# A change to a kernel

A Trainium2 kernel in raw Bass. Each change is traced through the code before it is run; then its result is given, and at the end why.

## The inputs

The reference program's inputs, by name, type and shape:

~~~text
L0_attn_a_x: float32 [8, 256, 128]
L0_attn_a_w_qkv: float32 [3072, 128]
L0_attn_a_w_out: float32 [128, 1024]
L0_attn_a_rel_bias: float32 [255, 16]
L0_attn_b_w_kv_down: float32 [128, 128]
L0_attn_b_w_kv_up: float32 [128, 2048]
L0_attn_b_w_q: float32 [128, 1024]
L0_attn_b_w_out: float32 [1024, 128]
L0_ffn_Wr: float32 [128, 8]
L0_ffn_br: float32 [8]
L0_ffn_ln_g: float32 [128]
L0_ffn_ln_b: float32 [128]
L0_ffn_W1: float32 [8, 128, 512]
L0_ffn_b1: float32 [8, 512]
L0_ffn_W2: float32 [8, 512, 128]
L0_ffn_b2: float32 [8, 128]
~~~

## The kernel

This version passes the check below. Parts that the changes do not touch are left out, as marked.

~~~python
from contextlib import ExitStack
import numpy as np
import concourse.bass as bass
from concourse import mybir
F32 = mybir.dt.float32
F32R = mybir.dt.float32r
I32 = mybir.dt.int32
U32 = mybir.dt.uint32
ALU = mybir.AluOpType
ACT = mybir.ActivationFunctionType
AX = mybir.AxisListType.X
NT = 16
NB = 8
NE = 8
NU = 8 * NB
NS = 23
REG = 2048 + 128
XROWS = NE * REG + 7 * 128
NOWHERE = 1 << 20
EPS = 1e-5
BIG = 3.0e38
MASKED = 1.0e30
ROUTED = {1: (0, 4), 3: (4, 8), 5: (8, 12), 6: (12, 14), 7: (14, 16)}
ROUTE_NO = {1: 0, 3: 1, 5: 2, 6: 3, 7: 4}
NR = len(ROUTED)
GROUPS = [(4 * g, min(4 * g + 4, NS)) for g in range(6)]
VALUES = {0: (0, 0), 2: (0, 1)}
for _b in range(NB):
    VALUES |= {8 * _b + 1: (_b, 2), 8 * _b + 3: (_b, 3)}
# ... lines 30 to 35 stand in the diff
    return b if c == 0 and 0 <= b < NB else None
def nrm1_by_dve(u):
    return u > NU - 4
def build(nc, t):
    pe, dve, act, pool, sp = nc.tensor, nc.vector, nc.scalar, nc.gpsimd, nc.sync
    ctx = ExitStack()
    def sem(name):
        return ctx.enter_context(nc.semaphore(name))
    def sb(name, shape, dt=F32, scope=None):
        return (scope or ctx).enter_context(nc.sbuf_tensor(name, shape, dt))
    ps = [ctx.enter_context(nc.psum_tensor(f"ps{i}", [128, 512], F32)) for i in range(8)]
    PT_ = ps[0]
    PS = ps[1:3]
    PP = ps[4:6]
    PO = ps[6]
# ... lines 51 to 60 stand in the diff
    gate = sb("gate", [128, NT])
    posi = sb("posi", [128, NT], I32)
    posf = sb("posf", [128, 4])
    run, runi = sb("run", [128, NE]), sb("runi", [128, NE], I32)
    bas, hot = sb("bas", [128, 4, NE]), sb("hot", [128, 4, NE])
    gmx, cnt = sb("gmx", [128, 4]), sb("cnt", [128, 64])
    padt = sb("padt", [128, 129])
    wqkh, wqkl = sb("wqkh", [128, 2048], F32R), sb("wqkl", [128, 2048], F32R)
    wvh, wvl = sb("wvh", [128, 1024], F32R), sb("wvl", [128, 1024], F32R)
    wo = sb("wo", [128, 8, 256], F32R)
    ident = sb("ident", [128, 128])
    tri = sb("tri", [128, 128])
# ... lines 73 to 87 left out
    base = ExitStack()
    a_ring = [sb(f"ring{i}", [128, 2, 2, 256], scope=base) for i in range(3)]
    a_pt = [sb(f"pt{i}", [128, 2, 512], scope=base) for i in range(2)]
    a_qk = [sb(f"qk{i}", [128, 512], scope=base) for i in range(2)]
    a_v = [sb(f"v{i}", [128, 2, 1024], scope=base) for i in range(2)]
# ... lines 93 to 95 left out
    a_oh = sb("oh", [128, 8, 256], F32R, scope=base)
    a_ol = sb("ol", [128, 8, 256], F32R, scope=base)
    a_xh = sb("xh", [128, 2, 128], scope=base)
    a_ph = sb("ph", [128, 2, 128], scope=base)
    a_oT = sb("oT", [128, 256], scope=base)
    a_pT = sb("pT", [128, 256], scope=base)
    a_xth = [sb(f"xth{i}", [128, 256], F32R, scope=base) for i in range(2)]
    a_xtl = [sb(f"xtl{i}", [128, 256], F32R, scope=base) for i in range(2)]
    a_mn = [sb(f"mn{i}", [128, 4], scope=base) for i in range(3)]
    a_sm = [sb(f"sm{i}", [128, 4], scope=base) for i in range(3)]
    a_rs = [sb(f"rs{i}", [128, 4], scope=base) for i in range(3)]
    s2 = sb("s2", [128, 2, 6], scope=base)
    m2 = sb("m2", [128, 2, 2], scope=base)
    r2 = sb("r2", [128, 2], scope=base)
    b_only = ExitStack()
    a_lth = [sb(f"lth{i}", [128, 256], F32R, scope=b_only) for i in range(2)]
    a_ltl = [sb(f"ltl{i}", [128, 256], F32R, scope=b_only) for i in range(2)]
    b_cm = sb("cm", [128, 256], scope=b_only)
    b_only.close()
    bw = ExitStack()
    bq = sb("bq", [128, 1024], scope=bw)
    bu = sb("bu", [128, 2048], scope=bw)
    bkd = sb("bkd", [128, 128], scope=bw)
    bo = sb("bo", [128, 8, 128], scope=bw)
# ... lines 120 to 126 stand in the diff
    wkn = sb("wkn", [128, 8, 128], scope=pre)
    wvn = sb("wvn", [128, 8, 128], scope=pre)
    pre.close()
# ... lines 130 to 142 stand in the diff
    f_row, f_ri = sb("f_row", [128, NS], scope=fs), sb("f_ri", [128, NS], I32, scope=fs)
# ... lines 144 to 154 stand in the diff
    p_set, p_nrm, p_xn, p_cm = sem("p_set"), sem("p_nrm"), sem("p_xn"), sem("p_cm")
    p_pow0, p_pow1, p_pow2 = sem("p_pow0"), sem("p_pow1"), sem("p_pow2")
# ... lines 157 to 176 stand in the diff
        eng.wait_ge(phase, 5 * n)
    xv = t["x"].rearrange("b (s p) d -> p (b s) d", p=128)
# ... lines 179 to 193 stand in the diff
        ins.then_inc(p_set, 1)
        set_n[0] += 1
        pool.wait_ge(p_set, set_n[0])
        return set_n[0]
    setup(pool.memset(ident[:, :], 0.0))
    k_id = setup(pool.affine_select(out=ident[:, :], in_=ident[:, :], compare_op=ALU.not_equal, fill=1.0,
                                    base=0, pattern=[[-1, 128]], channel_multiplier=1))
    k_h = setup(pool.memset(half[:, :], -0.5))
    setup(pool.memset(ones[:, :], 1.0))
# ... lines 203 to 214 stand in the diff
    k_iota = setup(pool.tensor_scalar(iota_e[:, :], iota_i[:, 0:NE], -1.0, float(NE), ALU.mult, ALU.add))
    setup(pool.memset(padt[:, 0:128], 0.0))
    k_padt = setup(pool.memset(padt[:, 128:129].bitcast(I32), NOWHERE))
    k_tok = setup(pool.iota(xn[:, :, 128:129].bitcast(I32).rearrange("p t a -> p (t a)"), pattern=[[128, NT]], base=0,
                            channel_multiplier=1))
    def bc2(a):
        return a[:, :].rearrange("p (a d) -> p a d", a=1).broadcast_to((128, 2, 128))
    def pool_pow(r, var, done, n):
        pool.wait_ge(var, n)
        pool.tensor_tensor(r[:, :], r[:, :], half[:, 0:2], ALU.pow).then_inc(done, 1)
    def pool_weigh(st, u):
        U = NU * st + u
# ... lines 227 to 229 left out
        for hh in range(1 if nrm1_by_dve(u) else 2):
            for it in range(2):
                w = 128 if causal and it == 0 else 256
                q = slice(2 * hh + it, 2 * hh + it + 1)
                i = pool.tensor_scalar(ring[:, hh, it, 0:w], ring[:, hh, it, 0:w], rs[:, q], 1.0, ALU.mult, ALU.mult)
        i.then_inc(p_nrm, 1)
    def pool_attention(st):
        to_send = []
        def send():
# ... lines 239 to 241 left out
            pool.indirect_dma_start(
                xs_dram, bass.IndirectOffsetOnAxis(ap=posi[:, j:j + 1].bitcast(U32), axis=0), xn[:, j, :], None
            ).then_inc(d_row, 16)
        pool_pow(rstd, v_var0, p_pow0, NB * st + 1)
        for s in range(NU + 12):
# ... lines 247 to 258 left out
            if (b := at(s, 15)) is not None:
# ... lines 260 to 264 left out
                pool.tensor_tensor(xx, xx, bc2(lng), ALU.mult).then_inc(p_set, 1)
                set_n[0] += 1
                pool.wait_ge(p_set, set_n[0])
                pool.tensor_tensor(xx, xx, bc2(lnb), ALU.add).then_inc(p_xn, 1)
# ... lines 269 to 272 left out
    def pool_experts(st):
        pool.wait_ge(v_run, st + 1)
        for e in (2, 5):
            r = pool.value_load(runi[0:1, e:e + 1], min_val=0, max_val=NE * REG)
            pool.dma_start(xs_dram[bass.ds(r, 128), :], padt[:, :]).then_inc(d_pad2, 16)
        for s in range(NS):
            pool.wait_ge(v_fy, NS * st + s + 1)
            pool.indirect_dma_start(
                ys_dram, bass.IndirectOffsetOnAxis(ap=f_xs[:, s, 128:129].bitcast(U32), axis=0), f_ys[:, s, :], None,
                bounds_check=NT * 128 - 1, oob_is_err=False).then_inc(d_ys, 16)
    def pool_program():
# ... lines 284 to 287 left out
        pool.memset(b_cm[:, :], 0.0).then_inc(p_set, 1)
        set_n[0] += 1
        pool.wait_ge(p_set, set_n[0])
        pool.affine_select(out=b_cm[:, :], in_=b_cm[:, :], compare_op=ALU.is_ge, fill=MASKED, base=128,
                           pattern=[[-1, 256]], channel_multiplier=1).then_inc(p_cm, 1)
# ... lines 293 to 296 left out
    def spare(use, done, n):
# ... lines 298 to 302 left out
        return ps[turn[0]]
    def three(out, ah, al, bh, bl, first=True, last=True):
        pe.matmul(out, ah, bh, start=first, stop=False)
        pe.matmul(out, al, bh, start=False, stop=False)
        return pe.matmul(out, ah, bl, start=False, stop=last)
    def tr(out, src):
        return pe.transpose(out, src, ident[:, :])
    def pe_weights(n):
        g, j = divmod(n, 2)
        for c in range(4):
            i = tr(ps[n][:, 128 * c:128 * c + 128], (wqn, wkn)[j][:, 4 * g + c, :])
        i.then_inc(t_m, 1)
    def pe_attention(st):
# ... lines 316 to 318 left out
        def pre_b(b):
            PX = spare(("x", B0 + b), v_x, B0 + b + 1)
            pe.wait_ge(v_xh, B0 + b + 1)
            for j in range(2):
                i = tr(PX[:, 128 * j:128 * j + 128], a_xh[:, j, :])
            i.then_inc(t_x, 1)
        def pre_c(b):
# ... lines 326 to 328 left out
            if b == 0:
                pe.wait_ge(a_kd, 1)
                pe.wait_ge(v_kd, 1)
            three(PX[:, 0:256], kdh[:, :], kdl[:, :], a_xth[b % 2][:, :], a_xtl[b % 2][:, :]).then_inc(t_lat, 1)
# ... lines 333 to 339 left out
        def values(b, n):
# ... lines 341 to 344 left out
            if b == 0:
                pe.wait_ge(a_wv, 3 if st else 2)
                pe.wait_ge(v_wv, 3 if st else 2)
            r = slice(512 * half_, 512 * half_ + 512)
            c = slice(128 * j, 128 * j + 128)
            three(PX[:, :], kH[b % 2][:, c], kL[b % 2][:, c], wvh[:, r], wvl[:, r]).then_inc(t_v, 1)
        def QK(u):
# ... lines 352 to 356 left out
            if u in ((0, 4), (0,))[st]:
                n = (2 + u // 2, 6)[st]
                pe.wait_ge(a_m, n)
                pe.wait_ge(v_m, n)
            if U0 + u:
                pe.wait_ge(a_t, U0 + u)
            r, r2_ = slice(128 * c, 128 * c + 128), slice(1024 + 128 * c, 1024 + 128 * c + 128)
            three(PT_[:, 0:256], wqkh[:, r], wqkl[:, r], a_xth[b % 2][:, :], a_xtl[b % 2][:, :])
            three(PT_[:, 256:512], wqkh[:, r2_], wqkl[:, r2_], kH[b % 2][:, :], kL[b % 2][:, :]).then_inc(t_t, 1)
        def S(u):
            qk = a_qk[u % 2]
            pe.wait_ge(a_t, U0 + u + 1)
            if U0 + u:
                pe.wait_ge(v_mn, 2 * (U0 + u))
            for it in range(2):
                w = 128 if causal and it == 0 else 256
                for hh in range(2):
                    rows = slice(64 * hh, 64 * hh + 64)
# ... lines 375 to 377 left out
        def TR(u):
# ... lines 379 to 382 left out
            for hh in range(2):
                bank = PP[hh]
                if u:
                    pe.wait_ge(v_pt1 if hh else a_pt0, U0 + u)
                for jt in range(2):
                    for it in range(2):
                        if causal and jt > it:
                            continue
                        i = tr(bank[:, 256 * jt + 128 * it:256 * jt + 128 * it + 128],
# ... lines 392 to 408 left out
        def out_weights(b):
            if b == 0:
                pe.wait_ge(a_wo, 3 if st else 2)
                pe.wait_ge(v_wo, 3 if st else 2)
        def out(b):
# ... lines 414 to 417 left out
            for c in range(8):
                i = three(PX[:, 0:256], wo[:, c, 0:128], wo[:, c, 128:256], a_oh[:, c, :], a_ol[:, c, :],
                          first=(c == 0), last=(c == 7))
            i.then_inc(t_out, 1)
        def out_2(b):
            PX = spare(("o2", B0 + b), v_res, NB * st + b + 1)
            pe.wait_ge(a_oTs, 7 * st + b + 1)
            for j in range(2):
                i = tr(PX[:, 128 * j:128 * j + 128], a_oT[:, 128 * j:128 * j + 128])
            i.then_inc(t_o2, 1)
        def out_last(*cs):
            b = NB - 1
            if cs[0] == 0:
                pe.wait_ge(v_mn, 2 * (U0 + NU))
            for c in cs:
                pe.wait_ge(a_o, U0 + 8 * b + c + 1)
                pe.wait_ge(v_o, U0 + 8 * b + c + 1)
                for j in range(2):
                    r = slice(128 * j, 128 * j + 128)
# ... lines 437 to 440 left out
        def post_b(b):
            PX = spare(("p", B0 + b), a_pTs, B0 + b + 1)
            pe.wait_ge(v_ph, B0 + b + 1)
            for j in range(2):
                i = tr(PX[:, 128 * j:128 * j + 128], a_ph[:, j, :])
# ... lines 446 to 454 left out
        def post_d(b):
# ... lines 456 to 460 left out
            if r == 0:
                pe.wait_ge(p_set, k_tri)
# ... lines 463 to 465 left out
        def extra(s):
            if s in (3, 4):
# ... lines 468 to 470 left out
                bank = spare(("wo", g), v_wo, g + 1)
                for j in range(4):
                    i = tr(bank[:, 128 * j:128 * j + 128], won[:, 512 * g + 128 * j:512 * g + 128 * j + 128])
                i.then_inc(t_wo, 1)
        if st == 0:
            pe.wait_ge(p_set, k_id)
# ... lines 477 to 480 left out
        if st == 0:
# ... lines 482 to 485 left out
            for g in range(2):
                for j in range(4):
                    i = tr(ps[4 + g][:, 128 * j:128 * j + 128], wvn[:, 4 * g + j, :])
# ... lines 489 to 509 left out
                out_2(b)
            if 4 <= s < NU + 4:
                PV(s - 4)
            if (b := at(s, 15)) is not None:
                post_b(b)
            if (b := at(s, 16)) is not None:
                post_c(b)
            if (b := at(s, 17)) is not None and b in ROUTED:
                post_d(b)
            if st == 0:
                extra(s)
    def pe_experts(st):
# ... lines 522 to 528 stand in the diff
        i.then_inc(t_fb, 1)
        def XT(g):
            a0, a1 = GROUPS[g]
# ... lines 532 to 590 stand in the diff
        pe_attention(0)
        end_phase(pe, 1)
        pe_experts(0)
        end_phase(pe, 2)
        pe_attention(1)
        end_phase(pe, 3)
        pe_experts(1)
    def act_high(high, src, done, scale=None):
        act.activation(high, src, ACT.Copy, scale=1.0 if scale is None else scale).then_inc(done, 1)
    def w_part(w, n):
        g, j = divmod(n, 2)
        return w[:, 1024 * j + 512 * g:1024 * j + 512 * g + 512]
    def w_scale(n):
        return None if n % 2 else -0.125
    def act_attention(st):
        causal = st == 1
        U0, B0 = NU * st, NB * st
        def pre_b(b):
# ... lines 609 to 616 left out
            act_high(a_xth[b % 2][:, :], ps[bank_of[("x", B0 + b)]][:, 0:256], a_x)
        def pre_c(b):
# ... lines 619 to 622 left out
            act_high(a_lth[b % 2][:, :], ps[bank_of[("l", b)]][:, 0:256], a_l)
        def keep(u):
# ... lines 625 to 628 left out
            act_high(a_oh[:, c, :], PO[:, 0:256], a_o)
        def T(u):
# ... lines 631 to 633 left out
            act.copy(a_qk[u % 2][:, :], PT_[:, :]).then_inc(a_t, 1)
        def values(b, n):
            j, half_ = n // 2, n % 2
            r = slice(512 * half_, 512 * half_ + 512)
# ... lines 638 to 640 left out
            act.copy(a_v[b % 2][:, j, r], ps[bank_of[("v", st, b, n)]][:, :]).then_inc(a_vs, 1)
        def TR(u):
# ... lines 643 to 645 left out
            if causal:
                act.copy(a_pt[u % 2][:, 0, 0:256], PP[0][:, 0:256])
                i = act.copy(a_pt[u % 2][:, 0, 384:512], PP[0][:, 384:512])
            else:
                i = act.copy(a_pt[u % 2][:, 0, :], PP[0][:, :])
            i.then_inc(a_pt0, 1)
        def expo(u):
            ring, mn, sm = a_ring[u % 3], a_mn[u % 3], a_sm[u % 3]
            for hh in range(2):
                act.wait_ge(v_mn, 2 * (U0 + u) + hh + 1)
                if u >= 3 and hh == 0:
                    act.wait_ge(v_rs, U0 + u - 2)
                for it in range(2):
                    w = 128 if causal and it == 0 else 256
                    q = slice(2 * hh + it, 2 * hh + it + 1)
                    i = act.activation(ring[:, hh, it, 0:w], ring[:, hh, it, 0:w], ACT.Exp,
                                       bias=mn[:, q], scale=-1.0, accum_out=sm[:, q])
            i.then_inc(a_ex, 1)
        def out(b):
            act.wait_ge(t_out, 7 * st + b + 1)
            if b:
                act.wait_ge(t_o2, 7 * st + b)
            act.copy(a_oT[:, :], ps[bank_of[("o", B0 + b)]][:, 0:256]).then_inc(a_oTs, 1)
        def post_b(b):
            act.wait_ge(t_pp, B0 + b + 1)
            if b:
                act.wait_ge(t_lg, B0 + b)
            act.copy(a_pT[:, :], ps[bank_of[("p", B0 + b)]][:, 0:256]).then_inc(a_pTs, 1)
        def post_d(b):
            n8 = 8 * (ROUTED[b][1] - ROUTED[b][0])
            r = NR * st + ROUTE_NO[b]
            act.wait_ge(t_cnt, r + 1)
            if r:
# ... lines 679 to 688 stand in the diff
                act_high(wo[:, 4 * g:4 * g + 4, 0:128],
                         ps[bank_of[("wo", g)]][:, :].rearrange("p (c n) -> p c n", c=4), a_wo)
        def products(*ns):
            for n in ns:
                act.wait_ge(t_m, n + 1)
                act_high(w_part(wqkh, n), ps[n][:, :], a_m, scale=w_scale(n))
        if st == 0:
            products(0, 1)
        pre_b(0)
        if st == 0:
            products(2, 3)
            for g in range(2):
                act.wait_ge(t_wv, g + 1)
                act_high(wvh[:, 512 * g:512 * g + 512], ps[4 + g][:, :], a_wv)
# ... lines 703 to 729 left out
    def gather(q, st, tiles):
# ... lines 731 to 733 left out
        where = [(s, q.value_load(f_ri[0:1, s:s + 1], min_val=0, max_val=XROWS - 128)) for s in tiles]
# ... lines 735 to 738 left out
        for s, r in where:
            q.dma_start(f_xs[:, s, :], xs_dram[bass.ds(r, 128), :]).then_inc(d_xs[s // 4], 16)
    def pads(q, st, es):
        q.wait_ge(v_run, st + 1)
        if st == 0:
            q.wait_ge(p_set, k_padt)
        for e in es:
            r = q.value_load(runi[0:1, e:e + 1], min_val=0, max_val=NE * REG)
            q.dma_start(xs_dram[bass.ds(r, 128), :], padt[:, :]).then_inc(d_pad, 16)
    def act_experts(st):
        pads(act, st, (1, 4, 7))
        for g in range(2):
            gather(act, st, [s for s in range(*GROUPS[g]) if s % 2])
        act.wait_ge(t_fb, st + 1)
        act.copy(f_b1[:, :, :], ps[7][:, 0:128].rearrange("p (f s) -> p f s", f=4)[:, :, 0:NS]).then_inc(a_fb, 1)
        def XT(g):
            n = 128 * (GROUPS[g][1] - GROUPS[g][0])
# ... lines 756 to 780 stand in the diff
                act.wait_ge(d_bu, 16)
                act_high(wqkh[:, 1024:2048], bu[:, 0:1024], a_m)
                act_high(wvh[:, :], bu[:, 1024:2048], a_wv)
                act.wait_ge(d_bo, 16)
                act_high(wo[:, :, 0:128], bo[:, :, :], a_wo)
                act.wait_ge(d_bkd, 16)
                act_high(kdh[:, :], bkd[:, :], a_kd)
            if s == 8:
                act.wait_ge(v_gs, st + 1)
                act.activation(f_sub[:, :, :], f_sub[:, :, :], ACT.Exp).then_inc(a_ge, 1)
            if s % 4 == 3 and s // 4 + 2 < 6:
                XT(s // 4 + 2)
# ... lines 793 to 795 left out
    def act_program():
        for j, w in enumerate((wqn, wkn)):
            act.dma_start(w[64:128, :, :], wq3[j, :, 1::2, :]).then_inc(d_wqk, 16)
        act.dma_start(wvn[64:128, :, :], wq3[2, :, 1::2, :]).then_inc(d_wv, 16)
        act.dma_start(a_T[:, 4:16, :], t["bias"][:, 4:16, :]).then_inc(d_T[1], 16)
# ... lines 801 to 808 left out
    def V(ins):
        ins.then_inc(v_c, 1)
        v_n[0] += 1
        dve.wait_ge(v_c, v_n[0])
    def low(low_, src, high, ready, n, done, scale=None):
        dve.wait_ge(ready, n)
        if scale is None:
            dve.tensor_tensor(low_, src, high.bitcast(F32), ALU.subtract).then_inc(done, 1)
        else:
            dve.scalar_tensor_tensor(low_, src, scale, high.bitcast(F32), ALU.mult, ALU.subtract).then_inc(done, 1)
    def norm_a(src, st_, m, r, var):
        dve.bn_stats(st_[:, 0, :], src[:, 0, :])
        V(dve.bn_stats(st_[:, 1, :], src[:, 1, :]))
        dve.bn_aggr(m[:, 0, :], st_[:, 0, :])
        V(dve.bn_aggr(m[:, 1, :], st_[:, 1, :]))
        dve.tensor_scalar(r[:, :], m[:, :, 1], EPS, None, ALU.add).then_inc(var, 1)
    def norm_b(dst, src, m, r, done):
        for j in range(2):
            i = dve.tensor_scalar(dst[:, j, :], src[:, j, :], m[:, j, 0:1], r[:, j:j + 1], ALU.subtract, ALU.mult)
        i.then_inc(done, 1)
    def by_tile(a, n):
        return a.rearrange("p (t e) -> p t e", e=1).broadcast_to((128, n, NE))
    def by_expert(a, n):
        return a.rearrange("p (t e) -> p t e", t=1).broadcast_to((128, n, NE))
    def choose(t0, t1):
        n = t1 - t0
        l, h, g = lg[:, t0:t1, :], hot[:, 0:n, :], gmx[:, 0:n]
        V(dve.tensor_reduce(g, l, AX, ALU.max))
        V(dve.tensor_tensor(h, l, by_tile(g, n), ALU.is_ge))
        V(dve.tensor_tensor(h, h, by_expert(iota_e[:, :], n), ALU.mult))
        V(dve.tensor_reduce(g, h, AX, ALU.max))
        dve.tensor_tensor(h, h, by_tile(g, n), ALU.is_equal).then_inc(v_hot, 1)
    def place(t0, t1, r):
# ... lines 842 to 844 left out
        V(dve.tensor_copy(bas[:, 0, :], run[:, :]))
        for j in range(1, n + 1):
            V(dve.tensor_tensor(bas[:, j, :] if j < n else run[:, :], c[:, 1, j - 1, :], bas[:, j - 1, :], ALU.add))
        b = bas[:, 0:n, :]
        dve.tensor_tensor(b, c[:, 0, :, :], b, ALU.add).then_inc(v_used, 1)
        dve.wait_ge(v_used, r + 1)
        V(dve.tensor_tensor(b, b, hot[:, 0:n, :], ALU.mult))
        V(dve.tensor_reduce(posf[:, 0:n], b, AX, ALU.add))
        dve.tensor_copy(posi[:, t0:t1], posf[:, 0:n]).then_inc(v_pos, 1)
    def start_rows():
        V(dve.tensor_scalar(run[:, :], iota_s[:, 0:NE], float(REG), None, ALU.mult))
    def add(st, j):
        dve.wait_ge(d_yt[j // 4], 16 * (st + 1))
        return dve.scalar_tensor_tensor(x[:, j, :], xn[:, j, 0:128], gate[:, j:j + 1], x[:, j, :], ALU.mult, ALU.add)
    def table(st, h, it):
# ... lines 860 to 864 left out
        return bass.AP(o.tensor, o.offset, [list(o.ap[0]), [4096 - 256 * h - 128, 2], [1, 128]])
    def dve_attention(st):
        causal = st == 1
        U0, B0 = NU * st, NB * st
        def pre_a(b):
            if st == 0:
                dve.wait_ge(*((d_x, 16) if b else (d_x0, 16)))
            else:
                add(0, 2 * b)
                V(add(0, 2 * b + 1))
# ... lines 875 to 880 left out
        def pre_b(b):
            low(a_xtl[b % 2][:, :], ps[bank_of[("x", B0 + b)]][:, 0:256], a_xth[b % 2][:, :], a_x, B0 + b + 1, v_x)
        def pre_c(b):
            low(a_ltl[b % 2][:, :], ps[bank_of[("l", b)]][:, 0:256], a_lth[b % 2][:, :], a_l, b + 1, v_l)
        def keep(u):
            c = u % 8
            low(a_ol[:, c, :], PO[:, 0:256], a_oh[:, c, :], a_o, U0 + u + 1, v_o)
        def S(u):
            c = u % 8
            ring, mn = a_ring[u % 3], a_mn[u % 3]
            if st == 0 and u < 8:
# ... lines 892 to 894 left out
                V(dve.tensor_copy(e, v[:, :, 255:256].rearrange("p a b -> p (a b)")))
                V(dve.tensor_tensor(v, e.rearrange("p (a b) -> p a b", b=1).broadcast_to((128, 2, 256)), v,
                                    ALU.subtract))
                if u == 0:
                    dve.wait_ge(p_set, k_T0)
            if st and u == 0:
                dve.wait_ge(p_cm, 1)
            for hh in range(2):
                bank = PS[hh]
# ... lines 904 to 907 left out
                for it in range(2):
                    w = 128 if causal and it == 0 else 256
                    i = dve.tensor_tensor_reduce(
                        ring[:, hh, it, 0:w], bank[:, 256 * it:256 * it + w], table(st, 2 * c + hh, it), 1.0, BIG,
                        ALU.add, ALU.min, mn[:, 2 * hh + it:2 * hh + it + 1])
                i.then_inc(v_mn, 1)
# ... lines 914 to 936 left out
        def out_last():
# ... lines 938 to 940 left out
            dve.tensor_tensor(xx[:, 0, :], PS[0][:, 0:128], xx[:, 0, :], ALU.add)
            V(dve.tensor_tensor(xx[:, 1, :], PS[1][:, 0:128], xx[:, 1, :], ALU.add))
            dve.tensor_tensor(xx[:, 0, :], PS[0][:, 128:256], xx[:, 0, :], ALU.add)
            dve.tensor_tensor(xx[:, 1, :], PS[1][:, 128:256], xx[:, 1, :], ALU.add).then_inc(v_res, 1)
            dve.wait_ge(v_res, B0 + b + 1)
            norm_a(xx, s2, m2, r2, v_var1)
        def out_2(b):
            xx = x[:, 2 * b:2 * b + 2, :]
            dve.wait_ge(t_o2, 7 * st + b + 1)
            dve.tensor_tensor(xx, ps[bank_of[("o2", B0 + b)]][:, 0:256].rearrange("p (a d) -> p a d", a=2), xx,
                              ALU.add).then_inc(v_res, 1)
# ... lines 952 to 959 left out
            norm_a(a_ph, s2, m2, r2, v_var2)
        def post_a2(b):
            dve.wait_ge(p_pow2, B0 + b + 1)
            norm_b(xn[:, 2 * b:2 * b + 2, 0:128], a_ph, m2, r2, v_xn)
        def post_c(b):
            dve.wait_ge(t_lg, B0 + b + 1)
            if st == 0 and b == 0:
                dve.wait_ge(d_ln, 48)
            dve.tensor_tensor(
                lg[:, 2 * b:2 * b + 2, :],
                ps[bank_of[("lg", B0 + b)]][:, 0:16].rearrange("p (t e) -> p t e", t=2),
                brb[:, :].rearrange("p (t e) -> p t e", t=1).broadcast_to((128, 2, NE)), ALU.add).then_inc(v_lg, 1)
# ... lines 972 to 993 stand in the diff
                    wo[:, 4 * g:4 * g + 4, 0:128], a_wo, g + 1, v_wo)
        def products(*ns):
            for n in ns:
                low(w_part(wqkl, n), ps[n][:, :], w_part(wqkh, n), a_m, n + 1, v_m, scale=w_scale(n))
        pre_a(0)
        if st == 0:
            products(0, 1)
        pre_a2(0)
        pre_b(0)
        if st == 0:
            products(2, 3)
            for g in range(2):
                r = slice(512 * g, 512 * g + 512)
                low(wvl[:, r], ps[4 + g][:, :], wvh[:, r], a_wv, g + 1, v_wv)
# ... lines 1008 to 1042 left out
    def dve_experts(st):
        dve.tensor_copy(runi[:, :], run[:, :]).then_inc(v_run, 1)
        tot = f_e[0]
        V(dve.scalar_tensor_tensor(tot[:, :], iota_s[:, 0:NE], -float(REG), run[:, :], ALU.mult, ALU.add))
        V(dve.tensor_tensor(f_k16[:, :, :], tot[:, :].rearrange("p (e k) -> p e k", k=1).broadcast_to((128, NE, 16)),
                            iota_k[:, :].rearrange("p (e k) -> p e k", e=1).broadcast_to((128, NE, 16)), ALU.is_gt))
        V(dve.tensor_reduce(f_e[1][:, :], f_k16[:, :, :], AX, ALU.add))
        a, o = f_e[1], [f_e[2], f_e[3], f_e[4]]
        for n, d in enumerate((1, 2, 4)):
            dve.tensor_copy(o[n][:, 0:d], a[:, 0:d])
            V(dve.tensor_tensor(o[n][:, d:], a[:, d:], a[:, 0:NE - d], ALU.add))
            a = o[n]
        V(dve.tensor_scalar(f_e[5][:, :], f_e[1][:, :], -128.0, float(REG), ALU.mult, ALU.add))
        V(dve.tensor_tensor(f_g[:, :, :], iota_s[:, :].rearrange("p (s e) -> p s e", e=1).broadcast_to((128, NS, NE)),
                            a[:, :].rearrange("p (s e) -> p s e", s=1).broadcast_to((128, NS, NE)), ALU.is_ge))
        V(dve.tensor_tensor(f_g2[:, :, :], f_g[:, :, :],
                            f_e[5][:, :].rearrange("p (s e) -> p s e", s=1).broadcast_to((128, NS, NE)), ALU.mult))
        V(dve.tensor_reduce(f_row[:, :], f_g2[:, :, :], AX, ALU.add))
        V(dve.scalar_tensor_tensor(f_row[:, :], iota_s[:, :], 128.0, f_row[:, :], ALU.mult, ALU.add))
        dve.tensor_copy(f_ri[:, :], f_row[:, :]).then_inc(v_rowi, 1)
        V(dve.memset(f_ef[:, NS:NS + 1], 0.0))
        V(dve.tensor_reduce(f_ef[:, 0:NS], f_g[:, :, :], AX, ALU.add))
        V(dve.tensor_scalar(f_ef[:, :], f_ef[:, :], float(NE - 1), None, ALU.min))
        dve.tensor_copy(f_ei[:, :], f_ef[:, 0:NS]).then_inc(v_ei, 1)
# ... lines 1067 to 1100 stand in the diff
                low(wvl[:, :], bu[:, 1024:2048], wvh[:, :], a_wv, 3, v_wv)
                low(wo[:, :, 128:256], bo[:, :, :], wo[:, :, 0:128], a_wo, 3, v_wo)
                low(kdl[:, :], bkd[:, :], kdh[:, :], a_kd, 1, v_kd)
            if s == 8:
                V(dve.tensor_reduce(gate[:, :], lg[:, :, :], AX, ALU.max))
                dve.tensor_tensor(f_sub[:, :, :], lg[:, :, :], by_tile(gate[:, :], NT), ALU.subtract).then_inc(v_gs, 1)
# ... lines 1107 to 1116 stand in the diff
        dve_attention(0)
        end_phase(dve, 1)
        dve_experts(0)
        end_phase(dve, 2)
        start_rows()
        dve_attention(1)
        end_phase(dve, 3)
        dve_experts(1)
        for j in range(NT):
            add(1, j).then_inc(v_end, 1)
    def sp_experts(st):
        pads(sp, st, (0, 3, 6))
        for g, (a0, a1) in enumerate(GROUPS):
            gather(sp, st, [s for s in range(a0, a1) if s >= 8 or s % 2 == 0])
        sp.wait_ge(d_ys, 16 * NS * (st + 1))
        for g in (0, 2):
            sp.dma_start(xn[:, 4 * g:4 * g + 4, 0:128], ysv[:, 4 * g:4 * g + 4, :]).then_inc(d_yt[g], 16)
    def sp_program():
        for j, w in enumerate((wqn, wkn)):
            sp.dma_start(w[0:64, :, :], wq3[j, :, 0::2, :]).then_inc(d_wqk, 16)
        sp.dma_start(x[:, 0:2, :], xv[:, 0:2, :]).then_inc(d_x0, 16)
        sp.dma_start(wvn[0:64, :, :], wq3[2, :, 0::2, :]).then_inc(d_wv, 16)
        sp.dma_start(a_T[:, 0:4, :], t["bias"][:, 0:4, :]).then_inc(d_T[0], 16)
        sp.dma_start(won[:, :], t["w_out_a"]).then_inc(d_won, 16)
        sp.dma_start(x[:, 2:16, :], xv[:, 2:16, :]).then_inc(d_x, 16)
        sp.dma_start(wr[:, :], t["Wr"]).then_inc(d_wr, 16)
        for dst, src, n in ((lng, "ln_g", 128), (lnb, "ln_b", 128), (brb, "br", NE)):
            sp.dma_start(dst[:, :], t[src].rearrange("(a d) -> a d", a=1).broadcast_to((128, n))).then_inc(d_ln, 16)
# ... lines 1145 to 1160 stand in the diff
        sp.dma_start(bkd[:, :], t["w_kv_down"]).then_inc(d_bkd, 16)
        sp.dma_start(bo[:, :, :], t["w_out_b"].rearrange("(c p) n -> p c n", p=128)).then_inc(d_bo, 16)
        end_phase(sp, 1)
        sp_experts(0)
        end_phase(sp, 2)
        end_phase(sp, 3)
        sp_experts(1)
        for g in range(4):
            sp.wait_ge(v_end, 4 * g + 4)
            sp.dma_start(ov[:, 4 * g:4 * g + 4, :], x[:, 4 * g:4 * g + 4, :]).then_inc(d_out, 16)
        sp.wait_ge(d_out, 64)
    pe_program()
# ... lines 1173 to 1180 left out
_SHORT = {"L0_attn_a_x": "x", "L0_attn_a_w_qkv": "w_qkv", "L0_attn_a_w_out": "w_out_a",
          "L0_attn_b_w_kv_down": "w_kv_down", "L0_attn_b_w_kv_up": "w_kv_up", "L0_attn_b_w_q": "w_q",
          "L0_attn_b_w_out": "w_out_b", "L0_ffn_Wr": "Wr", "L0_ffn_br": "br", "L0_ffn_ln_g": "ln_g",
          "L0_ffn_ln_b": "ln_b", "L0_ffn_W1": "W1", "L0_ffn_b1": "b1", "L0_ffn_W2": "W2", "L0_ffn_b2": "b2"}
def kernel(**inputs):
# ... lines 1186 to 1189 left out
    def give(name, a):
        arrays[f"in_{name}"] = a
        t[name] = nc.dram_tensor(f"in_{name}", a.shape, mybir.dt.from_np(a.dtype), kind="ExternalInput").ap()
# ... lines 1193 to 1197 left out
    give("bias", np.ascontiguousarray(rel[index].transpose(0, 2, 1)))
# ... lines 1199 to 1202 left out
~~~

## The check

Each version is built for the chip and then run in the instruction-level simulator with its race detector on. The run must end, and the outputs must be finite and agree with the reference within bounds. A version can fail by a data race, a semaphore race, a deadlock, NaN or inf, wrong values, a read of memory that it has not written, or a refusal by the build. The simulator fills memory that was never written with NaN and refuses most reads of bytes that still belong to an earlier tile.

## Change 1, to the kernel above

~~~diff
--- before.py
+++ after.py
@@ -30,6 +30,7 @@
     if _b:
         VALUES |= {8 * _b - 2: (_b, 0), 8 * _b - 1: (_b, 1)}
 VALUE_NO = {v: i for i, v in enumerate(VALUES[s] for s in sorted(VALUES))}
+D_W = 2 + 2 * NE
 LAST = {NU + 1: (0, 1, 2, 3), NU + 2: (4,), NU + 3: (5,), NU + 4: (6, 7)}
 def at(s, lag):
     b, c = divmod(s - lag, 8)
@@ -51,10 +52,10 @@
     xs_dram = nc.dram_tensor("xs_scratch", (XROWS, 129), F32).ap()
     ys_dram = nc.dram_tensor("ys_scratch", (NT * 128, 128), F32).ap()
     x = sb("x", [128, NT, 128])
-    w1h, w1l = sb("w1h", [128, NE * 512], F32R), sb("w1l", [128, NE * 512], F32R)
-    w2 = sb("w2", [128, NE * 4, 256], F32R)
-    b1s = sb("b1s", [128, 512], F32R)
-    b2s = sb("b2s", [128, 128], F32R)
+    w1 = sb("w1", [128, NE * 512])
+    w2 = sb("w2", [128, NE * 4, 128])
+    b1s = sb("b1s", [128, 512])
+    b2s = sb("b2s", [128, NE, 128])
     pid = sb("pid", [128, 1])
     pidi = sb("pidi", [128, 1], I32)
     xn = sb("xn", [128, NT, 129])
@@ -120,7 +121,6 @@
     bw.close()
     TA = sb("T", [128, 16 * 256 + 128], scope=base)
     a_T = TA[:, 0:4096].rearrange("p (h n) -> p h n", h=16)
-    stage = sb("stage", [128, 512], scope=base)
     base.close()
     pre = ExitStack()
     wqn = sb("wqn", [128, 8, 128], scope=pre)
@@ -130,13 +130,10 @@
     fs = ExitStack()
     f_xs = sb("f_xs", [128, NS, 129], scope=fs)
     f_ys = sb("f_ys", [128, NS, 128], scope=fs)
-    f_xth = [sb(f"f_xth{i}", [128, 512], F32R, scope=fs) for i in range(2)]
-    f_xtl = [sb(f"f_xtl{i}", [128, 512], F32R, scope=fs) for i in range(2)]
-    f_h = [sb(f"f_h{i}", [128, 512], scope=fs) for i in range(2)]
+    f_xt = [sb(f"f_xt{i}", [128, 512], scope=fs) for i in range(2)]
+    f_w1 = [sb(f"f_w1{i}", [128, 512], scope=fs) for i in range(3)]
     f_b1 = sb("f_b1", [128, 4, NS], scope=fs)
-    f_h2 = [sb(f"f_h2{i}", [128, 512], scope=fs) for i in range(2)]
-    f_hth = [sb(f"f_hth{i}", [128, 512], F32R, scope=fs) for i in range(3)]
-    f_htl = [sb(f"f_htl{i}", [128, 512], F32R, scope=fs) for i in range(3)]
+    f_ht = [sb(f"f_ht{i}", [128, 512], scope=fs) for i in range(3)]
     f_e = [sb(f"f_e{i}", [128, NE], scope=fs) for i in range(6)]
     f_g, f_g2 = sb("f_g", [128, NS, NE], scope=fs), sb("f_g2", [128, NS, NE], scope=fs)
     f_k16 = sb("f_k16", [128, NE, 16], scope=fs)
@@ -144,11 +141,11 @@
     f_ei = sb("f_ei", [128, NS], I32, scope=fs)
     f_sub = sb("f_sub", [128, NT, NE], scope=fs)
     f_ef = sb("f_ef", [128, NS + 1], scope=fs)
-    f_sel = sb("f_sel", [128, NS + 1], F32R, scope=fs)
+    f_sel = sb("f_sel", [128, NS + 1], scope=fs)
     fs.close()
     d_wqk, d_wv, d_x0, d_x, d_won = sem("d_wqk"), sem("d_wv"), sem("d_x0"), sem("d_x"), sem("d_won")
     d_T, d_wr, d_ln, d_empty = [sem("d_T0"), sem("d_T1")], sem("d_wr"), sem("d_ln"), sem("d_empty")
-    d_st, d_bq, d_bu, d_bkd, d_bo = sem("d_st"), sem("d_bq"), sem("d_bu"), sem("d_bkd"), sem("d_bo")
+    d_w, d_bq, d_bu, d_bkd, d_bo = sem("d_w"), sem("d_bq"), sem("d_bu"), sem("d_bkd"), sem("d_bo")
     d_row, d_pad, d_pad2, d_ys, d_out = sem("d_row"), sem("d_pad"), sem("d_pad2"), sem("d_ys"), sem("d_out")
     d_xs = [sem(f"d_xs{g}") for g in range(6)]
     d_yt = [sem(f"d_yt{g}") for g in range(4)]
@@ -157,20 +154,20 @@
     t_m, t_wv, t_wo = sem("t_m"), sem("t_wv"), sem("t_wo")
     t_x, t_lat, t_v, t_t, t_s, t_tr, t_pv = (sem(n) for n in ("t_x", "t_lat", "t_v", "t_t", "t_s", "t_tr", "t_pv"))
     t_out, t_o2, t_last, t_pp, t_lg, t_cnt = (sem(n) for n in ("t_out", "t_o2", "t_last", "t_pp", "t_lg", "t_cnt"))
-    t_fb, t_fx, t_fh, t_ft, t_fy = (sem(n) for n in ("t_fb", "t_fx", "t_fh", "t_ft", "t_fy"))
-    a_m, a_wv, a_wo, a_st = sem("a_m"), sem("a_wv"), sem("a_wo"), sem("a_st")
+    t_fb, t_fx, t_fh, t_fy = (sem(n) for n in ("t_fb", "t_fx", "t_fh", "t_fy"))
+    a_m, a_wv, a_wo = sem("a_m"), sem("a_wv"), sem("a_wo")
     a_x, a_l, a_vs, a_t, a_ex, a_pt0 = (sem(n) for n in ("a_x", "a_l", "a_vs", "a_t", "a_ex", "a_pt0"))
     a_o, a_oTs, a_pTs, a_cnt, a_kd = (sem(n) for n in ("a_o", "a_oTs", "a_pTs", "a_cnt", "a_kd"))
-    a_fb, a_fx, a_fh, a_fr, a_ge = (sem(n) for n in ("a_fb", "a_fx", "a_fh", "a_fr", "a_ge"))
+    a_fb, a_fx, a_fr, a_ge = (sem(n) for n in ("a_fb", "a_fx", "a_fr", "a_ge"))
     v_c = sem("v_c")
-    v_m, v_wv, v_wo, v_st, v_b0, v_kd = (sem(n) for n in ("v_m", "v_wv", "v_wo", "v_st", "v_b0", "v_kd"))
+    v_m, v_wv, v_wo, v_kd = (sem(n) for n in ("v_m", "v_wv", "v_wo", "v_kd"))
     v_x, v_l, v_mn, v_rs, v_nrm, v_pt1, v_o = (
         sem(n) for n in ("v_x", "v_l", "v_mn", "v_rs", "v_nrm", "v_pt1", "v_o"))
     v_var0, v_var1, v_var2, v_xh, v_res, v_ph, v_xn = (
         sem(n) for n in ("v_var0", "v_var1", "v_var2", "v_xh", "v_res", "v_ph", "v_xn"))
     v_lg, v_hot, v_used, v_pos = (sem(n) for n in ("v_lg", "v_hot", "v_used", "v_pos"))
     v_run, v_rowi, v_ei, v_sel, v_gs, v_end = (sem(n) for n in ("v_run", "v_rowi", "v_ei", "v_sel", "v_gs", "v_end"))
-    v_fx, v_fs, v_fl, v_fy = (sem(n) for n in ("v_fx", "v_fs", "v_fl", "v_fy"))
+    v_fw, v_fr, v_fy = sem("v_fw"), sem("v_fr"), sem("v_fy")
     phase = sem("phase")
     def end_phase(eng, n):
         eng.drain().then_inc(phase, 1)
@@ -179,15 +176,6 @@
     ov = t["out"].rearrange("b (s p) d -> p (b s) d", p=128)
     wq3 = t["w_qkv"].rearrange("(d c h) x -> c d h x", c=3, h=16)
     ysv = ys_dram.rearrange("(s p) d -> p s d", p=128)
-    chunks = []
-    for e in range(NE):
-        r = slice(512 * e, 512 * e + 512)
-        chunks.append((w1h[:, r], w1l[:, r], t["W1"][e]))
-        w = w2[:, 4 * e:4 * e + 4, :]
-        chunks.append((w[:, :, 0:128], w[:, :, 128:256], t["W2"][e].rearrange("(c p) d -> p c d", p=128)))
-    def staged(src):
-        return stage[:, :] if len(src.shape) == 2 else stage[:, :].rearrange("p (c d) -> p c d", c=4)
-    D_B1, D_B2 = 16 * 18, 16 * 20
     bank_of = {}
     set_n = [0]
     def setup(ins):
@@ -203,12 +191,9 @@
     k_tri = setup(pool.affine_select(out=tri[:, :], in_=ones[:, :], compare_op=ALU.is_gt, fill=0.0,
                                      base=0, pattern=[[1, 128]], channel_multiplier=-1))
     k_T0 = setup(pool.memset(TA[:, 4096:4224], 0.0))
-    setup(pool.memset(b1s[:, :].bitcast(F32), 0.0))
-    k_b0 = setup(pool.memset(b2s[:, :].bitcast(F32), 0.0))
-    setup(pool.memset(pid[:, :], -1.0))
-    for row in (0, 32):
-        setup(pool.iota(pidi[row:row + NE, :], pattern=[[0, 1]], base=0, channel_multiplier=1))
-        k_pid = setup(pool.tensor_copy(pid[row:row + NE, :], pidi[row:row + NE, :]))
+    k_b0 = setup(pool.memset(b1s[:, :], 0.0))
+    setup(pool.iota(pidi[:, :], pattern=[[0, 1]], base=0, channel_multiplier=1))
+    k_pid = setup(pool.tensor_copy(pid[:, :], pidi[:, :]))
     setup(pool.iota(iota_i[:, :], pattern=[[1, 32]], base=0, channel_multiplier=0))
     setup(pool.tensor_copy(iota_s[:, :], iota_i[:, 0:NS]))
     setup(pool.tensor_scalar(iota_k[:, :], iota_i[:, 0:16], 128.0, 0.0, ALU.mult, ALU.add))
@@ -522,7 +507,7 @@
         pe.wait_ge(v_ei, st + 1)
         pe.wait_ge(v_sel, st + 1)
         if st == 0:
-            pe.wait_ge(v_b0, 2)
+            pe.wait_ge(d_w, 16 * D_W)
         for f in range(4):
             i = pe.matmul(ps[7][:, 32 * f:32 * f + NS + 1], b1s[:, 128 * f:128 * f + 128], f_sel[:, :],
                           start=True, stop=True)
@@ -532,59 +517,46 @@
             bank = ps[g % 2]
             pe.wait_ge(d_xs[g], 16 * (a1 - a0) * (st + 1))
             if g >= 2:
-                pe.wait_ge(v_fx, 6 * st + g - 1)
+                pe.wait_ge(a_fx, 6 * st + g - 1)
             for s in range(a0, a1):
                 i = tr(bank[:, 128 * (s - a0):128 * (s - a0) + 128], f_xs[:, s, 0:128])
             i.then_inc(t_fx, 1)
         def H(s):
             g, j = divmod(s, 4)
-            bank = ps[2 + s % 2]
-            r = slice(128 * j, 128 * j + 128)
-            e = pe.value_load(f_ei[0:1, s:s + 1], min_val=0, max_val=NE - 1)
+            banks = ps[2 + s % 2], ps[4 + s % 2]
             if j == 0:
                 pe.wait_ge(a_fx, 6 * st + g + 1)
-                pe.wait_ge(v_fx, 6 * st + g + 1)
+            pe.wait_ge(v_fw, NS * st + s + 1)
             if s >= 2:
-                pe.wait_ge(a_fh, NS * st + s - 1)
-            if st == 0 and s == 0:
-                pe.wait_ge(v_st, 16)
-            wh, wl = w1h[:, bass.ds(e * 512, 512)], w1l[:, bass.ds(e * 512, 512)]
-            three(bank[:, :], f_xth[g % 2][:, r], f_xtl[g % 2][:, r], wh, wl).then_inc(t_fh, 1)
-        def HT(s):
-            bank = ps[4 + s % 2]
-            pe.wait_ge(a_fh, NS * st + s + 1)
-            if s >= 2:
-                pe.wait_ge(v_fs, NS * st + s - 1)
+                pe.wait_ge(a_fr, NS * st + s - 1)
+                pe.wait_ge(v_fr, NS * st + s - 1)
             for f in range(4):
-                i = tr(bank[:, 128 * f:128 * f + 128], f_h[s % 2][:, 128 * f:128 * f + 128])
-            i.then_inc(t_ft, 1)
+                r = slice(128 * f, 128 * f + 128)
+                i = pe.matmul(banks[f // 2][:, 128 * (f % 2):128 * (f % 2) + 128], f_w1[s % 3][:, r],
+                              f_xt[g % 2][:, 128 * j:128 * j + 128], start=True, stop=True)
+            i.then_inc(t_fh, 1)
         def Y(s):
             bank = ps[6 + s % 2]
             e = pe.value_load(f_ei[0:1, s:s + 1], min_val=0, max_val=NE - 1)
             pe.wait_ge(a_fr, NS * st + s + 1)
-            pe.wait_ge(v_fl, NS * st + s + 1)
+            pe.wait_ge(v_fr, NS * st + s + 1)
             if s >= 2:
                 pe.wait_ge(v_fy, NS * st + s - 1)
             else:
                 pe.wait_ge(a_fb, st + 1)
-            o = bank[:, 0:128]
             for f in range(4):
-                r = slice(128 * f, 128 * f + 128)
-                pe.matmul(bank[:, 0:256], f_hth[s % 3][:, r],
-                          w2[:, bass.ds(e * 4 + f, 1), :].rearrange("p a n -> p (a n)"), start=(f == 0), stop=False)
-                pe.matmul(o, f_htl[s % 3][:, r],
-                          w2[:, bass.ds(e * 4 + f, 1), 0:128].rearrange("p a n -> p (a n)"), start=False, stop=False)
-            pe.matmul(o, f_sel[:, s:s + 1].broadcast_to((128, 128)), b2s[:, :], start=False, stop=True).then_inc(t_fy, 1)
+                i = pe.matmul(bank[:, 0:128], f_ht[s % 3][:, 128 * f:128 * f + 128],
+                              w2[:, bass.ds(e * 4 + f, 1), :].rearrange("p a n -> p (a n)"),
+                              start=(f == 0), stop=(f == 3))
+            i.then_inc(t_fy, 1)
         XT(0)
-        for s in range(NS + 3):
+        for s in range(NS + 2):
             if s < NS:
                 H(s)
             if s == 0:
                 XT(1)
-            if 1 <= s <= NS:
-                HT(s - 1)
-            if s >= 3:
-                Y(s - 3)
+            if s >= 2:
+                Y(s - 2)
             if s % 4 == 3 and s // 4 + 2 < 6:
                 XT(s // 4 + 2)
     def pe_program():
@@ -679,10 +651,6 @@
                 act.wait_ge(v_used, r)
             act.copy(cnt[:, 0:2 * n8], ps[bank_of[("cnt", r)]][:, 0:2 * n8]).then_inc(a_cnt, 1)
         def extra(s):
-            if s % 3 == 1 and s // 3 < 16:
-                h, _, src = chunks[s // 3]
-                act.wait_ge(d_st, 16 * (s // 3 + 1))
-                act.copy(h, staged(src)).then_inc(a_st, 1)
             if s in (3, 4):
                 g = s - 3
                 act.wait_ge(t_wo, g + 1)
@@ -756,25 +724,22 @@
             act.wait_ge(t_fx, 6 * st + g + 1)
             if g >= 2:
                 act.wait_ge(t_fh, NS * st + 4 * (g - 2) + 4)
-            act_high(f_xth[g % 2][:, 0:n], ps[g % 2][:, 0:n], a_fx)
-        def H(s):
+            act.copy(f_xt[g % 2][:, 0:n], ps[g % 2][:, 0:n]).then_inc(a_fx, 1)
+        def relu(s):
             act.wait_ge(t_fh, NS * st + s + 1)
-            if s >= 2:
-                act.wait_ge(t_ft, NS * st + s - 1)
-            act.copy(f_h[s % 2][:, :], ps[2 + s % 2][:, :]).then_inc(a_fh, 1)
-        def relu(s):
-            act.wait_ge(v_fs, NS * st + s + 1)
             if s >= 3:
                 act.wait_ge(t_fy, NS * st + s - 2)
-            act.activation(f_hth[s % 3][:, :], f_h2[s % 2][:, :], ACT.Relu).then_inc(a_fr, 1)
+            if s == 0:
+                act.wait_ge(a_fb, st + 1)
+            for f in range(2):
+                r = slice(128 * f, 128 * f + 128)
+                i = act.activation(f_ht[s % 3][:, r], ps[2 + s % 2][:, r], ACT.Relu, bias=f_b1[:, f, s:s + 1])
+            i.then_inc(a_fr, 1)
         XT(0)
-        for s in range(NS + 3):
-            if 2 <= s < NS + 2:
-                relu(s - 2)
-            if s < NS:
-                H(s)
+        for s in range(NS):
             if s == 0:
                 XT(1)
+            relu(s)
             if s == 4 and st == 0:
                 act.wait_ge(d_bq, 16)
                 act_high(wqkh[:, 0:1024], bq[:, :], a_m, scale=-0.125)
@@ -972,22 +937,7 @@
             if b in ROUTED:
                 dve.wait_ge(v_lg, B0 + b + 1)
                 choose(*ROUTED[b])
-        def stage_bias(src, dst, w, d, n):
-            dve.wait_ge(d_st, d)
-            if n == 0:
-                dve.wait_ge(p_set, k_b0)
-            dve.tensor_copy(dst[0:NE, :], stage[0:NE, 0:w])
-            V(dve.tensor_copy(dst[32:32 + NE, :], stage[32:32 + NE, 0:w]))
-            dve.tensor_tensor(dst[32:32 + NE, :], stage[32:32 + NE, 0:w], dst[32:32 + NE, :].bitcast(F32),
-                              ALU.subtract).then_inc(v_b0, 1)
         def extra(s):
-            if s % 3 == 2 and s // 3 < 16:
-                h, l, src = chunks[s // 3]
-                low(l, staged(src), h, a_st, s // 3 + 1, v_st)
-            if s == 50:
-                stage_bias(t["b1"], b1s, 512, D_B1, 0)
-            if s == 56:
-                stage_bias(t["b2"], b2s, 128, D_B2, 1)
             if s in (3, 4):
                 g = s - 3
                 low(wo[:, 4 * g:4 * g + 4, 128:256], ps[bank_of[("wo", g)]][:, :].rearrange("p (c n) -> p c n", c=4),
@@ -1067,34 +1017,37 @@
         if st == 0:
             dve.wait_ge(p_set, k_pid)
         dve.tensor_scalar(f_sel[:, :], f_ef[:, :], pid[:, 0:1], None, ALU.is_equal).then_inc(v_sel, 1)
-        def XT(g):
-            n = 128 * (GROUPS[g][1] - GROUPS[g][0])
-            low(f_xtl[g % 2][:, 0:n], ps[g % 2][:, 0:n], f_xth[g % 2][:, 0:n], a_fx, 6 * st + g + 1, v_fx)
-        def HT(s):
-            h2, bank = f_h2[s % 2], ps[4 + s % 2]
-            dve.wait_ge(t_ft, NS * st + s + 1)
+        def relu(s):
+            dve.wait_ge(t_fh, NS * st + s + 1)
+            if s >= 3:
+                dve.wait_ge(t_fy, NS * st + s - 2)
             if s == 0:
                 dve.wait_ge(a_fb, st + 1)
-            if s >= 2:
-                dve.wait_ge(v_fl, NS * st + s - 1)
-            dve.tensor_tensor(h2[:, :].rearrange("p (f n) -> p f n", f=4), bank[:, :].rearrange("p (f n) -> p f n", f=4),
-                              f_b1[:, :, s:s + 1].broadcast_to((128, 4, 128)), ALU.add).then_inc(v_fs, 1)
-        def relu_low(s):
-            dve.wait_ge(a_fr, NS * st + s + 1)
-            dve.scalar_tensor_tensor(f_htl[s % 3][:, :], f_h2[s % 2][:, :], 0.0, f_hth[s % 3][:, :].bitcast(F32),
-                                     ALU.max, ALU.subtract).then_inc(v_fl, 1)
+            for f in range(2, 4):
+                r = slice(128 * f, 128 * f + 128)
+                i = dve.tensor_scalar(f_ht[s % 3][:, r], ps[4 + s % 2][:, 128 * f - 256:128 * f - 128], f_b1[:, f, s:s + 1], 0.0,
+                                      ALU.add, ALU.max)
+            i.then_inc(v_fr, 1)
         def Y(s):
+            e = dve.value_load(f_ei[0:1, s:s + 1], min_val=0, max_val=NE - 1)
             dve.wait_ge(t_fy, NS * st + s + 1)
-            dve.tensor_reduce(f_ys[:, s, :], ps[6 + s % 2][:, 0:256].rearrange("p (h d) -> p d h", h=2), AX,
-                              ALU.add).then_inc(v_fy, 1)
-        XT(0)
-        for s in range(NS + 3):
-            if s == 0:
-                XT(1)
-            if 1 <= s <= NS:
-                HT(s - 1)
-            if 2 <= s < NS + 2:
-                relu_low(s - 2)
+            dve.tensor_tensor(f_ys[:, s, :], ps[6 + s % 2][:, 0:128],
+                              b2s[:, bass.ds(e, 1), :].rearrange("p a n -> p (a n)"), ALU.add).then_inc(v_fy, 1)
+        def W(s):
+            e = dve.value_load(f_ei[0:1, s:s + 1], min_val=0, max_val=NE - 1)
+            if s >= 3:
+                dve.wait_ge(t_fh, NS * st + s - 2)
+            dve.tensor_copy(f_w1[s % 3][:, :], w1[:, bass.ds(e * 512, 512)]).then_inc(v_fw, 1)
+        dve.wait_ge(v_ei, st + 1)
+        if st == 0:
+            dve.wait_ge(d_w, 16 * D_W)
+        for s in range(3):
+            W(s)
+        for s in range(NS + 2):
+            if s < NS:
+                relu(s)
+            if s + 3 < NS:
+                W(s + 3)
             if s == 4 and st == 0:
                 low(wqkl[:, 0:1024], bq[:, :], wqkh[:, 0:1024], a_m, 5, v_m, scale=-0.125)
                 low(wqkl[:, 1024:2048], bu[:, 0:1024], wqkh[:, 1024:2048], a_m, 6, v_m)
@@ -1107,10 +1060,8 @@
                 dve.wait_ge(a_ge, st + 1)
                 V(dve.tensor_reduce(gate[:, :], f_sub[:, :, :], AX, ALU.add))
                 V(dve.reciprocal(gate[:, :], gate[:, :]))
-            if s >= 3:
-                Y(s - 3)
-            if s % 4 == 3 and s // 4 + 2 < 6:
-                XT(s // 4 + 2)
+            if s >= 2:
+                Y(s - 2)
     def dve_program():
         dve.wait_ge(p_set, k_iota)
         start_rows()
@@ -1145,16 +1096,14 @@
         sp.wait_ge(p_set, k_padt)
         sp.dma_start(xs_dram[NE * REG:XROWS, :].rearrange("(k p) d -> p k d", p=128),
                      padt[:, :].rearrange("p (k d) -> p k d", k=1).broadcast_to((128, 7, 129))).then_inc(d_empty, 16)
-        for n, (_, _, src) in enumerate(chunks):
-            if n:
-                sp.wait_ge(v_st, n)
-            sp.dma_start(staged(src), src).then_inc(d_st, 16)
-        sp.wait_ge(v_st, 16)
-        for row in (0, 32):
-            sp.dma_start(stage[row:row + NE, 0:512], t["b1"]).then_inc(d_st, 16)
-        sp.wait_ge(v_b0, 1)
-        for row in (0, 32):
-            sp.dma_start(stage[row:row + NE, 0:128], t["b2"]).then_inc(d_st, 16)
+        sp.wait_ge(p_set, k_b0)
+        sp.wait_ge(v_mn, 16)
+        sp.dma_start(b1s[0:NE, :], t["b1"]).then_inc(d_w, 16)
+        sp.dma_start(b2s[:, :, :], t["b2"].rearrange("(a e) d -> a e d", a=1).broadcast_to((128, NE, 128))
+                     ).then_inc(d_w, 16)
+        for e in range(NE):
+            sp.dma_start(w1[:, 512 * e:512 * e + 512], t["W1"][e]).then_inc(d_w, 16)
+            sp.dma_start(w2[:, 4 * e:4 * e + 4, :], t["W2"][e].rearrange("(c p) d -> p c d", p=128)).then_inc(d_w, 16)
         sp.wait_ge(v_mn, 2 * NU)
         sp.dma_start(bq[:, :], t["w_q"]).then_inc(d_bq, 16)
         sp.dma_start(bu[:, :], t["w_kv_up"]).then_inc(d_bu, 16)
~~~

### Trace

1. Hunks in order.
- Constants: `D_W = 2 + 2 * NE` = 18.
- Persistent buffers: `w1h/w1l/w2/b1s/b2s` in F32R become `w1`, `w2` [128,32,128], `b1s` and `b2s` [128,8,128] in F32.
- `stage` goes. In `fs`, fourteen 2 KiB tiles become `f_xt`×2, `f_w1`×3 and `f_ht`×3; `f_sel` is F32.
- Semaphores: `d_st, t_ft, a_st, a_fh, v_st, v_b0, v_fx, v_fs, v_fl` go; `d_w, v_fw, v_fr` arrive.
- `chunks` and `staged` go. Pool setup: the `b2s` memset goes and `pid` becomes a full iota.
- PE experts: bias wait, `XT`, `H` (banks 2/3 and 4/5, transposed output), `HT` removed, `Y` (banks 6/7, no bias matmul), 25 trips.
- ACT: staging removed; `XT` copies, `relu` reads banks 2/3.
- DVE: staging removed; `relu` on banks 4/5, `Y` adds `b2s`, `W` copies `f_w1`.
- SP: 18 direct weight loads counted on `d_w`.

2. Space and aliasing. Persistent bytes per partition fall: 16+16+32+2+0.5 KiB become 16+16+2+4 KiB. The `fs` set loses six tiles net (12 KiB). Does `fs` now reach `bq`/`bu`/`bo`, which are live during experts 0? `bw` was opened and closed just before `TA`, so it shares `TA`'s bytes: 4096+8192+512+4096 = 16896 = 4224*4. Below it in `base` are the rings (12288), `pt` (8192), `qk` (4096), `v` (16384), `oh` and `ol` (16384), over 57 KB. `fs` is 11868+11776+16384 plus about 4 KB, near 44 KB. It stays below. `stage` stood after `TA`, so its removal shifts neither.

3. Loads. SP issues `b1s`, `b2s` and eight pairs: 2+16 = 18 increments of 16, so 288 = `16 * D_W`. All share one semaphore in flight; the Trainium skill's page on DMA warns that intermediate counts do not identify bytes, but both waiters ask for the full 288. PE waits in `pe.wait_ge(d_w, 16 * D_W)` before the bias matmul, hence before `w2`; DVE waits before `W(0)`, hence before `w1` and `b2s`. The later stage inherits this.

4. Could the `b1s` load meet the memset? `sp.wait_ge(p_set, k_b0)` precedes it, and Pool's setup is serial. Rows 8 to 127 hold zeros from the full memset. `b2s` has no memset, yet its broadcast load covers 128×8×128, so nothing is unwritten. `sp.wait_ge(v_mn, 16)` is met after u=7, two increments per unit; SP's table and x loads stand earlier, so no cycle arises.

5. Bias selection. `pid` is 0..127 and `f_ef` is clamped to 7, so `f_sel[p, s]` is 1 only at p equal to the expert. The matmul gives `b1s[:, 128f:128f+128].T @ f_sel`, [128, 24] at column 32f. ACT copies it as [f, s] into `f_b1`. Four `start=True` matmuls in bank 7 clear bits, not data, and none continues a group. The low-half rows at 32 are gone together with their `pid` rows, so no double count.

6. `H` shapes. Stationary `f_w1[:, r]` is [d, 128 hidden], moving `f_xt` is [d, 128 tokens]; the output is [hidden, token]. f=0,1 go to bank 2+s%2, columns 0 and 128; f=2,3 to bank 4+s%2, columns 0 and 128. ACT reads `ps[2 + s % 2][:, r]` for f=0,1; DVE reads `128 * f - 256`, giving 0 and 128. Both add a per-hidden bias, now a per-partition operand, and clip. `Y` then contracts `f_ht` [hidden, token] with `w2` block e*4+f [hidden, d], giving [token, d]. W2's `(c p) d` makes c equal f. Right values, in F32 throughout.

7. `f_w1` ring. DVE runs `W(0..2)`, then `W(s+3)` after `relu(s)`. `W(3)` overwrites slot 0 after `t_fh >= 1` (+23 in stage 1), the end of `H(0)`; `W(22)` at s=19 waits for 20, the end of `H(19)`, also slot 1. `H(s)` waits `v_fw >= s+1`. `t_fh` is on the last of four matmuls, and the skill's TensorE page has matmuls finishing in program order.

8. Are the register reads legal and ready? `W` and `Y` load `f_ei` on DVE after `dve.wait_ge(v_ei, st + 1)`, so the same-engine write has landed. e is at most 7: `w1` ends at 4096, `b2s` at 8. A VectorE operand at a register-held offset is a form that the skill's PSUM page shows running. `Y` has one PSUM input and one SBUF input, within the limit of one PSUM tensor.

9. PSUM reuse. `H(2)` rewrites banks 2 and 4 after `a_fr >= 1` and `v_fr >= 1`, which are `relu(0)` on both engines. `Y(2)` rewrites bank 6 after `v_fy >= 1`. `Y(1)` takes bank 7, which held the bias; `a_fb` covers that. `XT(2)` rewrites bank 0 after `a_fx >= 1`, and ACT is now the only reader, so the lost `v_fx` wait left no reader uncovered.

10. `f_xt` and `f_ht`. ACT's `XT(2)` writes slot 0 after `t_fh >= 4`, the last `H` of group 0; `XT(5)` after 16, which is `H(15)`. `f_ht` slot 0 is rewritten at s=3 by ACT and DVE, each waiting `t_fy >= 1`, i.e. `Y(0)`. `Y(s)` waits both `a_fr` and `v_fr`, so all four quarters are written. `f_b1` is guarded on both engines by `a_fb` at s=0.

11. Deadlock, first trips. PE: `XT(0)`, `H(0)` (needs ACT `XT(0)` and `W(0)`), `XT(1)`, `H(1)`, `H(2)` (needs `relu(0)`), `Y(0)`. ACT's `XT(1)` precedes `relu(0)`, and PE's `XT(1)` needs no relu. At s=3 PE runs `H(3)`, `Y(1)`, `XT(2)`; ACT `relu(3)` needs `Y(0)`, then `XT(2)`; `H(4)` then has `a_fx >= 3`. `W(4)` ran at DVE s=1.

12. Middle and end. At s=4 DVE waits for ACT's high parts, which follow ACT's `relu(4)`; that needs `H(4)` and `Y(1)`, neither held by DVE's later work. At s=8 DVE raises `v_gs` before waiting `a_ge`, and ACT's `relu(8)` needs only `Y(5)`, which needs DVE `Y(3)` from s=5. At s=24 PE issues `Y(22)` after `v_fy >= 21` (DVE `Y(20)`, s=22); DVE `Y(22)` ends the loop. ACT's `XT(0)` before the loop and its 23 trips include every `XT` and both special trips.

13. Removed waits: no printed line still names a deleted semaphore or buffer. Left-out lines cannot be inspected.

14. Weighing. No fault was met. The riskiest new access is the rotating `f_w1` copy at a register offset, closed by `dve.wait_ge(t_fh, NS * st + s - 2)` and `pe.wait_ge(v_fw, NS * st + s + 1)`. The forecast is a pass, with residual doubt about the builder's handling of the new DVE register operands.

Verdict before the run: it passes the check (chance of passing: 87 in 100).

### Result

The version passed the check.

## Why change 1 passed

A near version failed with a data race:

~~~text
PsumBankConflict: PSUM bank conflict (core 0): Activation READ(ps2) and the earlier DVE READ(ps2) both use PSUM bank 2, partitions 0-31, and nothing orders them: the earlier instruction is DVE instruction #1022 and engine Activation is only synchronized with DVE instructions through #1018.
[cut]
~~~

From that version to this one:

~~~diff
--- before.py
+++ after.py
@@ -524,15 +524,15 @@
         def H(s):
             g, j = divmod(s, 4)
-            bank = ps[2 + s % 3]
+            banks = ps[2 + s % 2], ps[4 + s % 2]
             if j == 0:
                 pe.wait_ge(a_fx, 6 * st + g + 1)
             pe.wait_ge(v_fw, NS * st + s + 1)
-            if s >= 3:
-                pe.wait_ge(a_fr, NS * st + s - 2)
-                pe.wait_ge(v_fr, NS * st + s - 2)
+            if s >= 2:
+                pe.wait_ge(a_fr, NS * st + s - 1)
+                pe.wait_ge(v_fr, NS * st + s - 1)
             for f in range(4):
                 r = slice(128 * f, 128 * f + 128)
-                i = pe.matmul(bank[:, r], f_w1[s % 3][:, r], f_xt[g % 2][:, 128 * j:128 * j + 128],
-                              start=True, stop=True)
+                i = pe.matmul(banks[f // 2][:, 128 * (f % 2):128 * (f % 2) + 128], f_w1[s % 3][:, r],
+                              f_xt[g % 2][:, 128 * j:128 * j + 128], start=True, stop=True)
             i.then_inc(t_fh, 1)
         def Y(s):
@@ -734,5 +734,5 @@
             for f in range(2):
                 r = slice(128 * f, 128 * f + 128)
-                i = act.activation(f_ht[s % 3][:, r], ps[2 + s % 3][:, r], ACT.Relu, bias=f_b1[:, f, s:s + 1])
+                i = act.activation(f_ht[s % 3][:, r], ps[2 + s % 2][:, r], ACT.Relu, bias=f_b1[:, f, s:s + 1])
             i.then_inc(a_fr, 1)
         XT(0)
@@ -1026,5 +1026,5 @@
             for f in range(2, 4):
                 r = slice(128 * f, 128 * f + 128)
-                i = dve.tensor_scalar(f_ht[s % 3][:, r], ps[2 + s % 3][:, r], f_b1[:, f, s:s + 1], 0.0,
+                i = dve.tensor_scalar(f_ht[s % 3][:, r], ps[4 + s % 2][:, 128 * f - 256:128 * f - 128], f_b1[:, f, s:s + 1], 0.0,
                                       ALU.add, ALU.max)
             i.then_inc(v_fr, 1)
~~~

The two ReLU halves of one tile are read at the same time by different engines. Each half waits for the same increment: `act.wait_ge(t_fh, NS * st + s + 1)` and `dve.wait_ge(t_fh, NS * st + s + 1)`. Nothing orders ACT's read against DVE's.

The near version gave both halves one bank, `ps[2 + s % 3][:, r]`, with disjoint columns. Its message reports `Activation READ(ps2)` against `DVE READ(ps2)`, bank 2, "nothing orders them". The message does not name the pair; likely it is the two ReLU reads of one tile.

The deciding rule comes from the message and from the Trainium skill's page on PSUM: two engines may not use one bank and quadrant at once, two reads and disjoint columns included. The page measures the ScalarE and VectorE read pair as a collision on trn2. These kernels on a chip: not run.

What keeps this version right is `banks = ps[2 + s % 2], ps[4 + s % 2]`. ACT reads banks 2 and 3, and DVE reads 4 and 5, so the halves never share a bank. With two slots, `H(2)` rewrites banks 2 and 4, held by `pe.wait_ge(a_fr, NS * st + s - 1)` and the same wait on `v_fr`, each for 1 in stage 0.

The trace in hindsight. The forecast was right. Step 6 put the halves in separate banks and step 9 closed their reuse, but no step asked whether ACT's and DVE's unordered reads may share a bank, which is the rule the near version broke.

Step 11 is false in "`H(4)` then has `a_fx >= 3`": s=4 gives g=1, so the wait is for 2, met by ACT's `XT(1)`; 3 belongs to `H(8)`.

Step 12 is false in "`relu(8)` needs only `Y(5)`": it also waits for `t_fh` of 9, which is `H(8)`. That needs `v_fw` of 9, raised by `W(8)` at DVE s=5, `relu(6)` on both engines and ACT's `XT(2)` from s=3, all issued before s=8, so no cycle follows.

Step 13 left the omitted lines open. The result settles, for the build and simulator, step 14's doubt about register-held DVE operands.

To carry over. When work on one matmul result is split between ScalarE and VectorE with no wait between them, check that each engine's half lies in its own PSUM bank, since even reads of disjoint columns collide, and that the matmul reusing the banks waits for both engines.
